# Redistribution of the weight sum-of-squares quarters between the scalar and vector engines in the prologue

A Trainium2 kernel in raw Bass, reviewed for correctness before it was run.

## The reference

~~~python
import numpy as np
import jax
import jax.numpy as jnp
def _softmax(x, axis=-1):
    return jax.nn.softmax(x, axis=axis)
def _gelu(x):
    return jax.nn.gelu(x, approximate=True)
def _silu(x):
    return jax.nn.silu(x)
def _sigmoid(x):
    return jax.nn.sigmoid(x)
def _layernorm(x, axis=-1, eps=1e-05):
    m = jnp.mean(x, axis=axis, keepdims=True)
    v = jnp.var(x, axis=axis, keepdims=True)
    return (x - m) / jnp.sqrt(v + eps)
def _scatter_add(tgt, idx, src, axis=0):
    return tgt.at[idx].add(src)
def _segment_sum(src, seg, n):
    return jax.ops.segment_sum(src, seg, n)
kernel_name = 'mk_metaformer_d1_conv_nchw2048_r4_c02cf1'
def setup_inputs(seed: int=0):
    np.random.seed(seed)
    _w = jnp.asarray
    def _rec_inputs():
        import jax
        import jax.numpy as jnp
        _gk = jax.random.key(seed)
        x = -0.0002221 + 1 * jax.random.normal(jax.random.fold_in(_gk, 1), (16, 512, 24, 8), jnp.float32)
        return x
    x = _rec_inputs()
    def _L0_conv_setup():
        import jax, jax.numpy as jnp
        from jax import lax
        import numpy as np
        B, C, H, W = (16, 512, 24, 8)
        CR = C // 8
        key = jax.random.key(seed)
        k1, k2, k3, k4 = jax.random.split(key, 4)
        x = jax.random.normal(k1, (B, C, H, W), dtype=jnp.float32)
        fc1_w = jax.random.normal(k2, (CR, C), dtype=jnp.float32) * (1.0 / np.sqrt(C))
        fc2_w = jax.random.normal(k3, (C, CR), dtype=jnp.float32) * (1.0 / np.sqrt(CR))
        sa_w = jax.random.normal(k4, (1, 2, 7, 7), dtype=jnp.float32) * 0.1
        return {'x': x, 'fc1_w': fc1_w, 'fc2_w': fc2_w, 'sa_w': sa_w}
    _L0_conv_all = _L0_conv_setup()
    _L0_conv_in = {k: v for k, v in _L0_conv_all.items() if k in ('fc1_w', 'fc2_w', 'sa_w')}
    del _L0_conv_all
    def _L0_ffn_setup():
        import jax, jax.numpy as jnp
        import numpy as np
        EPS = 1e-05
        def _bitlinear(x, w):
            rms = jax.lax.rsqrt(jnp.maximum(jnp.mean(w * w), EPS))
            w_quant = jnp.clip(jnp.round(w * rms), -1.0, 1.0) / rms
            w_quant = jax.lax.stop_gradient(w_quant - w) + w
            scale = 127.0 / jnp.maximum(jnp.max(jnp.abs(x), axis=-1, keepdims=True), EPS)
            x_quant = jnp.clip(jnp.round(x * scale), -128.0, 127.0) / scale
            x_quant = jax.lax.stop_gradient(x_quant - x) + x
            return jnp.einsum('bsd,fd->bsf', x_quant, w_quant)
        key = jax.random.key(seed)
        k1, k2, k3 = jax.random.split(key, 3)
        n_embd, d_ff = (512, 2048)
        B, S = (4, 512)
        x = jax.random.normal(k1, (B, S, n_embd), dtype=jnp.float32)
        w1 = jax.random.normal(k2, (d_ff, n_embd), dtype=jnp.float32) * 0.02
        w2 = jax.random.normal(k3, (n_embd, d_ff), dtype=jnp.float32) * 0.02
        return {'x': x, 'w1': w1, 'w2': w2}
    _L0_ffn_all = _L0_ffn_setup()
    _L0_ffn_in = {k: v for k, v in _L0_ffn_all.items() if k in ('w1', 'w2')}
    del _L0_ffn_all
    return {'x': x, 'L0_conv_fc1_w': _L0_conv_in['fc1_w'], 'L0_conv_fc2_w': _L0_conv_in['fc2_w'], 'L0_conv_sa_w': _L0_conv_in['sa_w'], 'L0_ffn_w1': _L0_ffn_in['w1'], 'L0_ffn_w2': _L0_ffn_in['w2']}
def reference(x, L0_conv_fc1_w, L0_conv_fc2_w, L0_conv_sa_w, L0_ffn_w1, L0_ffn_w2):
    import jax
    import jax.numpy as jnp
    def _L0_conv_ref(x, fc1_w, fc2_w, sa_w):
        import jax, jax.numpy as jnp
        from jax import lax
        import numpy as np
        B, C, H, W = (16, 512, 24, 8)
        CR = C // 8
        avg = jnp.mean(x, axis=(2, 3))
        mx = jnp.max(x, axis=(2, 3))
        def mlp(v):
            return jax.nn.relu(v @ fc1_w.T) @ fc2_w.T
        ca = jax.nn.sigmoid(mlp(avg) + mlp(mx))
        x = x * ca[:, :, None, None]
        avg_s = jnp.mean(x, axis=1, keepdims=True)
        max_s = jnp.max(x, axis=1, keepdims=True)
        s = jnp.concatenate([avg_s, max_s], axis=1)
        s = lax.conv_general_dilated(s, sa_w, window_strides=(1, 1), padding=[(3, 3), (3, 3)], dimension_numbers=('NCHW', 'OIHW', 'NCHW'))
        return x * jax.nn.sigmoid(s)
    def _L0_ffn_ref(x, w1, w2):
        import jax, jax.numpy as jnp
        import numpy as np
        EPS = 1e-05
        def _bitlinear(x, w):
            rms = jax.lax.rsqrt(jnp.maximum(jnp.mean(w * w), EPS))
            w_quant = jnp.clip(jnp.round(w * rms), -1.0, 1.0) / rms
            w_quant = jax.lax.stop_gradient(w_quant - w) + w
            scale = 127.0 / jnp.maximum(jnp.max(jnp.abs(x), axis=-1, keepdims=True), EPS)
            x_quant = jnp.clip(jnp.round(x * scale), -128.0, 127.0) / scale
            x_quant = jax.lax.stop_gradient(x_quant - x) + x
            return jnp.einsum('bsd,fd->bsf', x_quant, w_quant)
        h = _bitlinear(x, w1)
        h = jax.nn.gelu(h, approximate=False)
        out = _bitlinear(h, w2)
        return out
    def _gn(v, G=32, eps=1e-05):
        B_, C_, H_, W_ = v.shape
        g = v.reshape(B_, G, C_ // G, H_, W_)
        m = jnp.mean(g, axis=(2, 3, 4), keepdims=True)
        s = jnp.var(g, axis=(2, 3, 4), keepdims=True)
        return ((g - m) / jnp.sqrt(s + eps)).reshape(v.shape)
    def _ln_c(v, eps=1e-06):
        m = jnp.mean(v, axis=1, keepdims=True)
        s = jnp.var(v, axis=1, keepdims=True)
        return (v - m) / jnp.sqrt(s + eps)
    def _ln_t(v, eps=1e-05):
        m = jnp.mean(v, axis=-1, keepdims=True)
        s = jnp.var(v, axis=-1, keepdims=True)
        return (v - m) / jnp.sqrt(s + eps)
    def _to_tokens(v):
        B_, C_, H_, W_ = v.shape
        return v.reshape(B_, C_, H_ * W_).transpose(0, 2, 1)
    def _from_tokens(t, like):
        B_, C_, H_, W_ = like.shape
        return t.transpose(0, 2, 1).reshape(B_, C_, H_, W_)
    x = x + _L0_conv_ref(_ln_c(x), L0_conv_fc1_w, L0_conv_fc2_w, L0_conv_sa_w)
    t = _to_tokens(x)
    t = t + _L0_ffn_ref(_ln_t(t), L0_ffn_w1, L0_ffn_w2)
    x = _from_tokens(t, x)
    return x
_drawn_inputs = setup_inputs
def setup_inputs(seed=0):
    import zlib
    import numpy as np
    out = dict(_drawn_inputs(seed))
    spreads = {}
    factors = {}
    for name, (base, spread) in spreads.items():
        noise = np.random.default_rng([zlib.crc32(name.encode()), seed]).standard_normal(out[name].shape)
        drawn = base * np.exp(spread * noise) if base else spread * noise
        out[name] = jnp.asarray(drawn.astype(out[name].dtype))
    for name, factor in factors.items():
        out[name] = (out[name] * factor).astype(out[name].dtype)
    return out
~~~

## The kernel before

This version passed the check below.

Parts that the change does not touch are left out, as marked.

~~~python
import concourse.bass as bass
from concourse import mybir
from contextlib import ExitStack
def metaformer_kernel(nc, x, fc1_w, fc2_w, sa_w, w1, w2, out):
    f32, f16, bf16 = mybir.dt.float32, mybir.dt.float16, mybir.dt.bfloat16
    ALU, ACT, AX = mybir.AluOpType, mybir.ActivationFunctionType, mybir.AxisListType
    B, C, H, W = x.shape
    F = w1.shape[0]
    J = fc1_w.shape[0]
    KS = sa_w.shape[2]
    HALO = KS // 2
    P = 128
    IMG = H * W
    TOK = 2 * IMG
    NT = TOK // P
    NC = C // P
    NF = F // P
    FB = F // 512
    NP = B // 2
    ROWS = P // W
    SPLIT = IMG - P
    EPS = 1e-5
    LN_EPS1, LN_EPS2 = 1e-6, 1e-5
    F16_ZERO = 1536.0
    MAGIC = 1.5 * 2 ** 23 + 0x6600
    x_v = x.rearrange("b (k p) h w -> b p k (h w)", p=P)
    out_v = out.rearrange("b (k p) h w -> b p k (h w)", p=P)
    ctx = ExitStack()
    with ctx:
        def sb(name, shape, dt=f32):
            return ctx.enter_context(nc.sbuf_tensor(name, shape, dt))
        def pb(name, shape, dt=f32):
            return ctx.enter_context(nc.psum_tensor(name, shape, dt))
        def sem(name):
            return ctx.enter_context(nc.semaphore(name))
        w1_room = sb("w1_room", [P, NF * C])
        w1_raw = w1_room[:, :].rearrange("p (k c) -> p k c", c=C)
        w2_raw = sb("w2_raw", [P, NC, F])
        w1T = sb("w1T", [P, NC, F], f16)
        w2T = sb("w2T", [P, NF, C], f16)
        fc1_raw = sb("fc1_raw", [J, C])
        fc2_raw = sb("fc2_raw", [P, NC, J])
        fc1T = sb("fc1T", [P, NC, J])
        fc2T = sb("fc2T", [J, C])
        w_sq = sb("w_sq", [P, 2, 4])
        w_sum = sb("w_sum", [P, 2])
        w_ms = sb("w_ms", [P, 2])
        w_rms = sb("w_rms", [P, 2])
        w_unit = sb("w_unit", [P, 2])
        inv_n = sb("inv_n", [P, P])
        half_pow = sb("half_pow", [P, NT])
        id32 = sb("id32", [P, P])
        id16 = sb("id16", [P, P], f16)
        idb = sb("idb", [P, P], bf16)
        TAPS = KS * W
        DIAG0 = P
        diagonal = sb("diagonal", [TAPS, DIAG0 + TAPS + P], bf16)
        taps_rev = sb("taps_rev", [TAPS, 2, W])
        taps = sb("taps", [TAPS, 2, W])
        taps_r1 = sb("taps_r1", [TAPS, 2, W])
        taps_split = sb("taps_split", [TAPS, 3, 2, W], bf16)
        band = sb("band", [P, 3, 2, 3 * ROWS, W], bf16)
        band_mid = sb("band_mid", [P, 3, 2, ROWS, W], bf16)
        img_pick = sb("img_pick", [6, TOK], bf16)
        x_in = [sb(f"x_in{i}", [P, NC, TOK]) for i in range(2)]
        xt = [sb(f"xt{i}", [P, NT, C]) for i in range(2)]
        v1 = sb("v1", [P, NT, C])
        pv = [sb(f"pv{i}", [P, NT, C]) for i in range(2)]
        t = [sb(f"t{i}", [P, NT, C]) for i in range(2)]
        cen = [sb(f"cen{i}", [P, C]) for i in range(2)]
        xq = [sb(f"xq{i}", [P, NT, NC, P], f16) for i in range(2)]
        g = [w1_room[:, i * F:(i + 1) * F] for i in range(2)]
        hq = [sb(f"hq{i}", [P, NF, P], f16) for i in range(2)]
        res = [sb(f"res{i}", [P, C]) for i in range(2)]
        out_sb = [w1_room[:, 2 * F + i * NC * TOK:2 * F + (i + 1) * NC * TOK].rearrange("p (k t) -> p k t", k=NC)
                  for i in range(2)]
        junk = sb("junk", [P, F], bf16)
        junk_v = sb("junk_v", [P, F], bf16)
        junk_p = sb("junk_p", [P, C], bf16)
        junk_m = sb("junk_m", [P, 2, IMG], bf16)
        sharp_bias = sb("sharp_bias", [P, 1])
        st1 = sb("st1", [P, NT, 6])
        mv1 = sb("mv1", [P, NT, 2])
        minus_mean = sb("minus_mean", [P, NT])
        ve1 = sb("ve1", [P, NT])
        rs1 = sb("rs1", [P, NT])
        pooled = sb("pooled", [P, NC, 4])
        stat_r1 = sb("stat_r1", [P, NT, 2])
        stat_split = sb("stat_split", [P, NT, 2, 3], bf16)
        conv_sum = sb("conv_sum", [P, NT])
        hid_r = sb("hid_r", [J, 4])
        hid = sb("hid", [J, 2])
        ca_tanh = sb("ca_tanh", [P, NC, 2])
        ca = sb("ca", [P, NC, 2])
        ca_r1 = sb("ca_r1", [P, NC, 2])
        ca_split = sb("ca_split", [P, NC, 2, 3], bf16)
        caT = sb("caT", [6, C], bf16)
        ch_stat = [sb(f"ch_stat{i}", [P, NT, 2]) for i in range(2)]
        sg_tanh = [sb(f"sg_tanh{i}", [P, NT]) for i in range(2)]
        sg = [sb(f"sg{i}", [P, NT]) for i in range(2)]
        st2 = sb("st2", [P, 6])
        mv2 = [sb(f"mv2_{i}", [P, 2]) for i in range(2)]
        ve2 = sb("ve2", [P, 1])
        rs2 = [sb(f"rs2_{i}", [P, 1]) for i in range(2)]
        amax1 = sb("amax1", [P, 1])
        lim1 = sb("lim1", [P, 1])
        rec1 = sb("rec1", [P, 1])
        q1 = [sb(f"q1_{i}", [P, 1]) for i in range(2)]
        s1 = [sb(f"s1_{i}", [P, NT]) for i in range(2)]
        amax2 = sb("amax2", [P, 2])
        lim2 = sb("lim2", [P, 1])
        lim127 = sb("lim127", [P, 1])
        q2 = [sb(f"q2_{i}", [P, 1]) for i in range(2)]
        s2 = [sb(f"s2_{i}", [P, 1]) for i in range(2)]
        ps_h = [pb(f"ps_h{i}", [P, 512]) for i in range(2)]
        ps_t = [pb(f"ps_t{i}", [P, 1024], f16) for i in range(2)]
        ps_o = pb("ps_o", [P, 512])
        front = [pb(f"front{i}", [P, 512]) for i in range(2)]
        small = pb("small", [P, 512])
        front16 = [b[:, :].bitcast(f16) for b in front]
        h_start = [ps_h[0][:, :], ps_h[1][:, :], ps_h[0][:, :], ps_h[1][:, :]]
        h_loop = [ps_h[0][:, :], ps_h[1][:, :], ps_t[1][:, :].bitcast(f32), ps_h[0][:, :]]
        fc1_ps = small[0:J, 16:20]
        fc2_ps = small[:, 32:32 + 2 * NC].rearrange("p (k i) -> p k i", i=2)
        conv_ps = small[:, 48:48 + 3 * NT].rearrange("p (o j) -> p o j", j=3)
        ms_ps = ps_o[:, 4 * P - 2:4 * P]
        ROW_COLS = 3 * 2 * W
        BAND_ROWS = ROWS + 2 * HALO
        PER_BANK = 512 // ROW_COLS
        band_ps = [(0, PER_BANK, ps_h[0][:, 0:PER_BANK * ROW_COLS]),
                   (PER_BANK, PER_BANK, ps_h[1][:, 0:PER_BANK * ROW_COLS]),
                   (2 * PER_BANK, BAND_ROWS - 2 * PER_BANK,
                    small[:, 256:256 + (BAND_ROWS - 2 * PER_BANK) * ROW_COLS])]
        caT_ps = small[:, 128:128 + C // 2].bitcast(bf16)
        x_loaded = [sem(f"x_loaded{i}") for i in range(2)]
        w1_loaded = [sem(f"w1_loaded{i}") for i in range(4)]
        w2_loaded = [sem(f"w2_loaded{i}") for i in range(4)]
        fc_loaded = sem("fc_loaded")
        taps_loaded = sem("taps_loaded")
        out_stored = [sem(f"out_stored{i}") for i in range(2)]
        consts_ready = sem("consts_ready")
        masks_ready = sem("masks_ready")
        taps_zeroed = sem("taps_zeroed")
        band_zeroed = sem("band_zeroed")
        fc_turned = sem("fc_turned")
        fc_ready = sem("fc_ready")
        taps_turned = sem("taps_turned")
        taps_ready = sem("taps_ready")
        w_clipped = sem("w_clipped")
        band_placed = sem("band_placed")
        band_ready = sem("band_ready")
        squares_done = sem("squares_done")
        w_sum_ready = sem("w_sum_ready")
        ms_ready = sem("ms_ready")
        w_ms_ready = sem("w_ms_ready")
        w_rms_ready = sem("w_rms_ready")
        w_even_rounded = sem("w_even_rounded")
        w_odd_rounded = sem("w_odd_rounded")
        w_turned = sem("w_turned")
        w_copied_s = sem("w_copied_s")
        w_copied_v = sem("w_copied_v")
        w_unit_ready = sem("w_unit_ready")
        vector_step = sem("vector_step")
        pool_step = sem("pool_step")
        waits_passed = sem("waits_passed")
        x_turned = sem("x_turned")
        xt_ready = sem("xt_ready")
        stats1_ready = sem("stats1_ready")
        normed = sem("normed")
        v1_turned = sem("v1_turned")
        max_ready = sem("max_ready")
        mean_ready = sem("mean_ready")
        stat_ready = sem("stat_ready")
        conv_sum_ready = sem("conv_sum_ready")
        fc1_done = sem("fc1_done")
        hid_ready = sem("hid_ready")
        fc2_done = sem("fc2_done")
        ca_tanh_ready = sem("ca_tanh_ready")
        ca_ready = sem("ca_ready")
        ca_turned = sem("ca_turned")
        caT_ready = sem("caT_ready")
        ca_spread = sem("ca_spread")
        scaled = sem("scaled")
        summed = sem("summed")
        conv_done = sem("conv_done")
        sg_tanh_ready = sem("sg_tanh_ready")
        stats2_ready = sem("stats2_ready")
        rs2_ready = sem("rs2_ready")
        q1_ready = sem("q1_ready")
        cen_rounded = sem("cen_rounded")
        xq_turned = sem("xq_turned")
        xq_ready = sem("xq_ready")
        h_done = sem("h_done")
        g_ready = sem("g_ready")
        q2_ready = sem("q2_ready")
        g_rounded = sem("g_rounded")
        h_turned = sem("h_turned")
        hq_ready = sem("hq_ready")
        o_done = sem("o_done")
        res_ready = sem("res_ready")
        res_turned = sem("res_turned")
        out_ready = sem("out_ready")
        block = ctx.enter_context(nc.Block())
        class Pair:
            def __init__(self, j, c):
                self.j, self.c, self.par = j, c, c % 2
            def at(self, k, more=0):
                return self.j * (2 * k) + (k * self.c + more)
            def half(self, k, more=0):
                return self.j * k + (k * (self.c // 2) + more)
            def plus(self, d):
                return Pair(self.j, self.c + d)
        class Tile:
            def __init__(self, pair, s):
                self.pair, self.s = pair.plus(s // NT), s % NT
                self.par = (self.pair.par * NT + self.s) % 2
            def at(self, k=1, more=0):
                return self.pair.at(NT * k, self.s * k + more)
        SQUARES_BY_VECTOR = [(2,), (1, 2)]
        BY_VECTOR = [(1, 3), (1, 5)]
        BY_SCALAR = [[n for n in range(8) if n not in BY_VECTOR[k]] for k in range(2)]
        def copied(k, n):
            for semaphore, banks in ((w_copied_v, BY_VECTOR), (w_copied_s, BY_SCALAR)):
                if n in banks[k]:
                    return semaphore, k * len(banks[0]) + banks[k].index(n) + 1
        def wait(eng, semaphore, value):
            if not isinstance(value, int) or value > 0:
                eng.wait_ge(semaphore, value)
        def weight_block(k, n, m):
            return (m // 2, 2 * n + m % 2) if k == 0 else (n // 2, n % 2 * 8 + m)
        def weight_dst(k, n):
            if k == 0:
                return w1T[:, :, 2 * n * P:(2 * n + 2) * P]
            return w2T[:, n % 2 * 8:(n % 2 + 1) * 8, tile_cols(n // 2)]
        def weight_src(k, n):
            return ps_t[n % 2][:, :].rearrange("p (a b) -> p a b", b=2 * P if k == 0 else P)
        def quarter(k, raw, i):
            return raw[:, 4 * i:4 * i + 4, :] if k == 0 else raw[:, i, :]
        OUT_BANK, V1_BANK, XQ_BANK, X_BANK, CA_BANK = [0, 1, 0], [1, 0, 0, 0], [1, 1, 0], [0, 1, 1], [0, 1, 1]
        TURN = 2 * (NT * (7 + 5 + 1) + 9)
        def wait_all(eng, pairs):
            for semaphore, value in pairs:
                wait(eng, semaphore, value)
        def steady(eng):
            eng.sem_inc(waits_passed, 1)
        def low_halves(ap):
            return ap.bitcast(f16).rearrange("p (c two) -> p c two", two=2)[:, :, 0]
        def tile_cols(s):
            return slice(s * P, (s + 1) * P)
        @block.sync
        def _(sp):
            def load_x(pair, source=None):
                wait(sp, x_turned, pair.at(NT, -NT))
                for i in range(2):
                    src = x_v[pair.at(2, i) if source is None else source * 2 + i]
                    sp.dma_start(x_in[pair.par][:, :, i * IMG:(i + 1) * IMG], src).then_inc(x_loaded[pair.par], 16)
            def store_out(pair):
                for i in range(2):
                    wait(sp, out_ready, pair.at(NT, 2 + i))
                    sp.dma_start(out_v[pair.at(2, i)], out_sb[pair.par][:, :, i * IMG:(i + 1) * IMG]).then_inc(out_stored[pair.par], 16)
            for par in range(2):
                sp.sem_inc(out_stored[par], 32)
            sp.wait_ge(taps_zeroed, 1)
            for wi in range(W):
                first = max(0, wi + HALO - (W - 1))
                last = min(KS - 1, wi + HALO)
                slot = (W - 1) - (wi + HALO - first)
                sp.dma_start(taps_rev[wi:TAPS:W, :, slot:slot + last - first + 1],
                             sa_w[0, :, :, first:last + 1].rearrange("c d k -> d c k")).then_inc(taps_loaded, 16)
            w1_v = w1.rearrange("(k p) c -> p k c", p=P)
            w2_v = w2.rearrange("(k p) f -> p k f", p=P)
            for i in range(4):
                sp.dma_start(w1_raw[:, 4 * i:4 * i + 4, :], w1_v[:, 4 * i:4 * i + 4, :]).then_inc(w1_loaded[i], 16)
            load_x(Pair(0, 1))
            for i in range(4):
                sp.dma_start(w2_raw[:, i, :], w2_v[:, i, :]).then_inc(w2_loaded[i], 16)
            load_x(Pair(0, 2))
            with sp.Fori(0, 2) as j:
                load_x(Pair(j, 3))
                store_out(Pair(j, 0))
                load_x(Pair(j, 4))
                store_out(Pair(j, 1))
            load_x(Pair(0, 7))
            store_out(Pair(0, 4))
            load_x(Pair(0, 8), source=NP - 2)
            store_out(Pair(0, 5))
            store_out(Pair(0, 6))
            store_out(Pair(0, 7))
            for par in range(2):
                sp.wait_ge(out_stored[par], 32 * NP // 2 + 32)
        @block.gpsimd
        def _(pool):
            made = [0]
            def step(ins):
                made[0] += 1
                ins.then_inc(pool_step, 1)
            pool.memset(taps_rev[:, :, :], 0.0).then_inc(taps_zeroed, 1)
            for m in (id32, id16, idb):
                step(pool.memset(m[:, :], 0.0))
            step(pool.memset(diagonal[:, :], 0.0))
            step(pool.memset(img_pick[:, :], 1.0))
            step(pool.memset(half_pow[:, :], -0.5))
            pool.wait_ge(pool_step, made[0])
            for m in (id32, id16, idb):
                pool.affine_select(out=m[:, :], in_=m[:, :], compare_op=ALU.not_equal, fill=1.0, base=0,
                                   pattern=[[-1, P]], channel_multiplier=1).then_inc(consts_ready, 1)
            pool.affine_select(out=diagonal[:, :], in_=diagonal[:, :], compare_op=ALU.not_equal, fill=1.0,
                               base=-DIAG0, pattern=[[1, DIAG0 + TAPS + P]],
                               channel_multiplier=-1).then_inc(consts_ready, 1)
            pool.affine_select(out=img_pick[:, 0:IMG], in_=img_pick[:, 0:IMG], compare_op=ALU.is_ge, fill=0.0,
                               base=2, pattern=[[0, IMG]], channel_multiplier=-1).then_inc(consts_ready, 1)
            pool.affine_select(out=img_pick[:, IMG:TOK], in_=img_pick[:, IMG:TOK], compare_op=ALU.is_ge, fill=0.0,
                               base=-3, pattern=[[0, IMG]], channel_multiplier=1).then_inc(consts_ready, 1)
            pool.memset(band[:, :, :, :, :], 0.0).then_inc(band_zeroed, 1)
            pool.memset(band_mid[:, :, :, :, :], 0.0).then_inc(band_zeroed, 1)
            def weight_rms(k):
                pool.wait_ge(w_ms_ready, k + 1)
                pool.tensor_tensor(w_rms[:, k:k + 1], w_ms[:, k:k + 1], half_pow[:, 0:1], ALU.pow).then_inc(w_rms_ready, 1)
            def round_weights(k, raw):
                pool.wait_ge(w_rms_ready, k + 1)
                for i in (1, 3):
                    part = quarter(k, raw, i)
                    pool.tensor_scalar(part, part, w_rms[:, k:k + 1], MAGIC, ALU.mult, ALU.add).then_inc(w_odd_rounded, 1)
            class Chain:
                def __init__(self, done):
                    self.done, self.j, self.turn = done, 0, 0
                def mark(self, ins):
                    self.done += 1
                    ins.then_inc(pool_step, 1)
                def link(self, ins):
                    self.mark(ins)
                    pool.wait_ge(pool_step, self.j * self.turn + self.done)
            chain = Chain(made[0])
            def rstd(out_ap, tmp, var, eps, n, signal):
                steady(pool)
                chain.link(pool.tensor_scalar(tmp, var, eps, 1.0, ALU.add, ALU.mult))
                pool.tensor_tensor(out_ap, tmp, half_pow[:, 0:n], ALU.pow).then_inc(signal, 1)
            def normalise1(pair, *tiles):
                cols = slice(tiles[0], tiles[-1] + 1)
                wait(pool, stats1_ready, pair.at(NT, tiles[-1] + 1))
                steady(pool)
                chain.link(pool.tensor_scalar(ve1[:, cols], mv1[:, cols, 1], LN_EPS1, 1.0, ALU.add, ALU.mult))
                chain.mark(pool.tensor_tensor(rs1[:, cols], ve1[:, cols], half_pow[:, cols], ALU.pow))
                chain.link(pool.tensor_scalar(minus_mean[:, cols], mv1[:, cols, 0], -1.0, 0.0, ALU.mult, ALU.add))
                wait(pool, v1_turned, pair.at(NC))
                wait(pool, scaled, pair.at(NT))
                steady(pool)
                for s in tiles:
                    pool.tensor_scalar(v1[:, s, :], xt[pair.par][:, s, :], minus_mean[:, s:s + 1], rs1[:, s:s + 1],
                                       ALU.add, ALU.mult).then_inc(normed, 1)
            def rstd2(tile):
                wait(pool, stats2_ready, tile.at(1, 1))
                wait(pool, q1_ready, tile.at(1, -1))
                rstd(rs2[tile.par][:, :], ve2[:, :], mv2[tile.par][:, 1:2], LN_EPS2, 1, rs2_ready)
            def round_x(tile):
                wait(pool, q1_ready, tile.at(1, 1))
                c = cen[tile.par]
                steady(pool)
                pool.tensor_scalar(c[:, :], c[:, :], q1[tile.par][:, 0:1], MAGIC, ALU.mult, ALU.add).then_inc(cen_rounded, 1)
            def round_g(tile):
                wait(pool, q2_ready, tile.at(1, 1))
                c = g[tile.par]
                steady(pool)
                pool.tensor_scalar(c[:, :], c[:, :], q2[tile.par][:, 0:1], MAGIC, ALU.mult, ALU.add).then_inc(g_rounded, 1)
            normalise1(Pair(0, 0), 0, 1, 2)
            weight_rms(0)
            round_weights(0, w1_raw)
            normalise1(Pair(0, 1), 0, 1, 2)
            rstd2(Tile(Pair(0, 0), 0))
            round_x(Tile(Pair(0, 0), 0))
            weight_rms(1)
            round_weights(1, w2_raw)
            rstd2(Tile(Pair(0, 0), 1))
            round_x(Tile(Pair(0, 0), 1))
            round_g(Tile(Pair(0, 0), 0))
            rstd2(Tile(Pair(0, 0), 2))
            round_x(Tile(Pair(0, 0), 2))
            round_g(Tile(Pair(0, 0), 1))
            normalise1(Pair(0, 2), 0, 1, 2)
            def body(pair, attend, normalise):
                for s in range(NT):
                    if normalise:
                        rstd2(Tile(pair.plus(1), s))
                        round_x(Tile(pair.plus(1), s))
                    if attend and s == NT - 1:
                        normalise1(pair.plus(3), 0)
                    if normalise or s < NT - 2:
                        round_g(Tile(pair, s + 2))
                if attend:
                    normalise1(pair.plus(3), 1, 2)
            entry = chain.done
            with pool.Fori(0, 3) as j:
                chain.j, chain.turn = j, 2 * (3 + 3 + NT)
                body(Pair(j, 0), True, True)
                body(Pair(j, 1), True, True)
                assert chain.done - entry == chain.turn
            chain.j, chain.done = 0, entry + 3 * chain.turn
            body(Pair(0, 6), False, True)
            body(Pair(0, 7), False, False)
        @block.scalar
        def _(act):
            for i in range(2):
                act.dma_start(x_in[0][:, :, i * IMG:(i + 1) * IMG], x_v[i]).then_inc(x_loaded[0], 16)
            act.dma_start(fc1_raw[:, :], fc1_w).then_inc(fc_loaded, 16)
            act.dma_start(fc2_raw[:, :, :], fc2_w.rearrange("(k p) j -> p k j", p=P)).then_inc(fc_loaded, 16)
            def copy(out_ap, in_ap, signal, func=ACT.Copy, **more):
                act.activation(out_ap, in_ap, func, **more).then_inc(signal, 1)
            def copy_x(tile, bank):
                wait(act, x_turned, tile.at(1, 1))
                wait(act, q1_ready, tile.at(1, 1 - 2 * NT))
                copy(xt[tile.pair.par][:, tile.s, :], front[bank][:, :], xt_ready)
            def token_mean(pair, k, bank):
                wait(act, max_ready, pair.at(NC, k + 1))
                if k == 0:
                    wait(act, fc1_done, pair.at(1))
                for i in range(2):
                    wait(act, mean_ready, pair.at(2 * NC, 2 * k + i - 1))
                    copy(junk_m[:, i, :], front[bank][:, i * IMG:(i + 1) * IMG], mean_ready, scale=1.0 / IMG,
                         accum_out=pooled[:, k, 2 + i:3 + i])
# ... lines 420 to 463 left out
            def squares(k, raw, loaded, turns):
                for turn in turns:
                    i = [i for i in range(4) if i not in SQUARES_BY_VECTOR[k]][turn]
                    act.wait_ge(loaded[i], 16)
                    wait(act, squares_done, 3 * k + turn)
# ... lines 469 to 568 left out
        def _(dve):
# ... lines 570 to 690 left out
            def squares(k, raw, loaded):
                for i in SQUARES_BY_VECTOR[k]:
                    dve.wait_ge(loaded[i], 16)
                    part = quarter(k, raw, i)
# ... lines 695 to 1119 left out
_INS = ["x", "L0_conv_fc1_w", "L0_conv_fc2_w", "L0_conv_sa_w", "L0_ffn_w1", "L0_ffn_w2"]
def kernel(**inputs):
# ... lines 1122 to 1127 left out
    for name in _INS:
        a = _np.ascontiguousarray(inputs[name])
        arrays[f"in_{name}"] = a
        args.append(nc.dram_tensor(f"in_{name}", a.shape, _mybir.dt.from_np(a.dtype), kind="ExternalInput").ap())
    shape = inputs["x"].shape
    args.append(nc.dram_tensor("out_0", shape, _mybir.dt.float32, kind="ExternalOutput").ap())
# ... lines 1134 to 1137 left out
~~~

## The change

The prologue computes the mean square of each FFN weight matrix in four quarters, shared between ScalarE and VectorE. The new table leaves one quarter of each matrix to VectorE: quarter 2 of `w1` and quarter 3 of `w2`. ScalarE is meant to take the other three. This relieves VectorE during the busy prologue and leaves it the last `w2` quarter to arrive.

~~~diff
--- before.py
+++ after.py
@@ -215,9 +215,9 @@
                 self.pair, self.s = pair.plus(s // NT), s % NT
                 self.par = (self.pair.par * NT + self.s) % 2
             def at(self, k=1, more=0):
                 return self.pair.at(NT * k, self.s * k + more)
-        SQUARES_BY_VECTOR = [(2,), (1, 2)]
+        SQUARES_BY_VECTOR = [(2,), (3,)]
         BY_VECTOR = [(1, 3), (1, 5)]
         BY_SCALAR = [[n for n in range(8) if n not in BY_VECTOR[k]] for k in range(2)]
         def copied(k, n):
             for semaphore, banks in ((w_copied_v, BY_VECTOR), (w_copied_s, BY_SCALAR)):
~~~

## The check

The check is the build for the chip, then a run in the instruction-level simulator with its race detector on. The run must end, and the outputs must be finite and agree with the reference within bounds. The ways it can end:

A. it passes
B. a data race: two accesses to the same memory (SBUF, PSUM or DRAM) that nothing orders, a PSUM bank conflict among them
C. a semaphore race: a wait that different increments can meet, or an increment or clear that is not ordered with a wait and can change what the wait sees
D. deadlock or hang: instructions wait on each other for ever, whether the build finds the cycle, the simulator stops, or the run times out
E. NaN or inf turns up in an output or on the way
F. wrong values: finite, but they differ from the reference by more than the check allows
G. a read of memory that was never written or still holds another tile's data, or an access out of bounds
H. the build refuses the kernel: no space, an operand or instruction that the hardware rules do not allow, or a check of the builder such as low-precision accumulation
I. the chip stops the program with an error

## The review, before the run

The edit changes one table, but that table decides who writes `w_sq` and who waits on `w2_loaded`.

**k = 0.** The entry stays `(2,)`. ScalarE's list is `[0, 1, 3]`, turns 0 to 2 wait for 0, 1 and 2, and `squares_done` reaches 3. Unchanged and safe.

**k = 1 before.** VectorE squares quarters 1 and 2. ScalarE's list is `[0, 3]`, so turns 0 and 1 wait for 3 and 4, and the count ends at 5. A turn 2 would index past a two-element list and fail the build. As the old version passed, its calls for `w2` cover exactly turns 0 and 1.

**k = 1 after.** VectorE squares only quarter 3. ScalarE's list grows to `[0, 1, 2]`, so a turn 2 is now needed. The helper does not derive its trips from the list: it runs `for turn in turns`, and `turns` comes from the caller.

The call sites are not shown and the diff does not change them. No count such as `4 - len(SQUARES_BY_VECTOR[k])` appears in the shared definitions. The base in `wait(act, squares_done, 3 * k + turn)` is a literal, which suggests counts written by hand. With the old turns 0 and 1, ScalarE squares quarters 0 and 1, VectorE squares 3, and nobody squares quarter 2.

**`w_sq`.** It is `[P, 2, 4]`, one column per quarter and matrix. The visible gpsimd code never clears it. Three of the four columns for `w2` would be written. The sum feeding `w_sum` would read a fourth that holds the simulator's NaN. This place deserves the least trust.

**`squares_done`.** With the old turns it still ends at 5, so a consumer waiting for 5 is released and reads the hole; no hang hides the fault. If the turns did follow the list, the count would be 6. A literal wait for 5 would then let the sum run beside the third square, which would be a data race.

**`w2_loaded[2]`.** Previously VectorE's `dve.wait_ge(loaded[i], 16)` ordered quarter 2's DMA before later uses. With quarter 2 skipped, neither `squares` helper waits for it. In-place rounding of that even quarter then follows no wait on `w2_loaded[2]`. That rounding comes later than the `w_sq` read, because rounding needs `w_rms`.

**Quarters 1 and 3.** Pool rounds them in place after `pool.wait_ge(w_rms_ready, k + 1)`. ScalarE now waits for the load of 1 and VectorE for 3. Both squares should precede the RMS. Safe.

**Load order and deadlock.** `load_x(Pair(0, 1))` has an `x_turned` target of `NT - NT = 0`, so it does not wait. `load_x(Pair(0, 2))` does wait, but it comes after the `w2` loads. Quarter 3 arriving last costs time and closes no cycle. A hand-written prologue total on `vector_step` could be one too high with one vector square fewer, but such chains appear to count as they build, as Pool's does.

**Scratch.** Every quarter is 2048 elements: four rows of 512 for `w1`, one row of 2048 for `w2`. That fits `junk` and `junk_v`, both `[P, F]`. ScalarE's reuse is ordered by its `squares_done` wait, and VectorE has fewer reuses. Safe.

**Shapes, banks, numerics.** No tensor size, PSUM bank, dtype or instruction form changes. Index 3 is in range for `quarter`, `w2_loaded` and `w_sq`. Complete coverage would change only the engine that accumulates each partial sum, so wrong finite values are unlikely.

The remaining doubt is whether hidden code computes the turns and the final wait. An uncovered column should be met at the first sum over `w2`, as a never-written read that could also be reported simply as NaN.

A 12%, B 12%, C 2%, D 4%, E 24%, F 3%, G 42%, H 1%, I 0%

Forecast: G

## The result

The version read memory that it had not written, or went out of bounds.

~~~text
RuntimeError: Attempt to read data for sbuf tensor w_sq (id: 14) accessed memory that's partially uninitialized
~~~

## The repair

A later version passed the same check. Against the failing version:

~~~diff
--- before.py
+++ after.py
@@ -210,19 +210,19 @@
                 return self.j * k + (k * (self.c // 2) + more)
             def plus(self, d):
                 return Pair(self.j, self.c + d)
         class Tile:
             def __init__(self, pair, s):
                 self.pair, self.s = pair.plus(s // NT), s % NT
                 self.par = (self.pair.par * NT + self.s) % 2
             def at(self, k=1, more=0):
                 return self.pair.at(NT * k, self.s * k + more)
-        SQUARES_BY_VECTOR = [(2,), (3,)]
+        SQUARES_BY_VECTOR = [(1,), (2,3)]
         BY_VECTOR = [(1, 3), (1, 5)]
         BY_SCALAR = [[n for n in range(8) if n not in BY_VECTOR[k]] for k in range(2)]
         def copied(k, n):
             for semaphore, banks in ((w_copied_v, BY_VECTOR), (w_copied_s, BY_SCALAR)):
                 if n in banks[k]:
                     return semaphore, k * len(banks[0]) + banks[k].index(n) + 1
         def wait(eng, semaphore, value):
             if not isinstance(value, int) or value > 0:
                 eng.wait_ge(semaphore, value)
~~~

## Why

**The fault.** The change alters the second entry of `SQUARES_BY_VECTOR` from `(1, 2)` to `(3,)`. VectorE follows that table directly: its helper runs `for i in SQUARES_BY_VECTOR[k]:`, so for `w2` it now squares one quarter instead of two.

ScalarE does not follow the table alone. It runs `for turn in turns:` and maps each turn through `[i for i in range(4) if i not in SQUARES_BY_VECTOR[k]][turn]`. The table decides which quarter a turn means; the caller decides how many turns there are. The change touches no caller.

**The arithmetic for `k = 1`.** Before, the ScalarE list was `[0, 3]`. A turn 2 would have raised an index error while the kernel was being built, and that version passed, so its `w2` turns were at most 0 and 1.

After the change the list is `[0, 1, 2]`. The same two turns pick quarters 0 and 1, and VectorE picks 3. Quarter 2 goes to nobody. `w_sq` is `[P, 2, 4]`, so one of the four `w2` columns is never written, and the simulator reports `w_sq` as "partially uninitialized" when it is read.

For `k = 0` the entry is `(2,)` in both versions, so that half is as it was in the passing version.

**Why nothing hangs.** Two ScalarE turns still bring `squares_done` from 3 to 5, by the base in `wait(act, squares_done, 3 * k + turn)`. The count therefore shows no gap to whatever waits on it. The increment itself and VectorE's own order are in lines not printed.

**The repair.** Its one changed line has two parts. The second entry becomes `(2,3)`: VectorE takes two quarters again, the ScalarE list is `[0, 1]`, and turns 0 and 1 cover both. All four columns are written, so this is a cure and not a silenced check. It also brings back a VectorE wait on `w2_loaded[2]`, which the failing version lost together with that quarter.

The first entry goes from `(2,)` to `(1,)`. Its length stays one and coverage stays complete, with ScalarE taking `[0, 2, 3]`. It should have nothing to do with this fault, but no run tries it apart. By the same arithmetic, changing only the second entry should suffice (not run), and so should keeping `(3,)`, adding a ScalarE turn 2 for `w2` and raising any later `squares_done` count that depends on it (not run).

**What is not settled.** The calls of ScalarE's `squares` and the line that sums `w_sq` are not printed, and the message names neither a column nor an instruction. If the turns were computed from the table, all quarters would be squared, and a sum released one increment too early could give the same message. The literal `3 * k` and a repair that restores the length of two fit both readings, but the first needs fewer assumptions.

## On a chip

It would do harm on a chip too: the `w2` mean square would take in whatever the unwritten `w_sq` column holds, and even a zero there would lose a quarter of the sum, raising `w_rms` by about 15 percent if the quarters are alike, and so changing the rounding of `w2`. This rests on the code and on the reading that a quarter is skipped; nothing shown says what unwritten SBUF holds on a chip.

## The review in hindsight

The review was right, in both the letter and the tensor. The deciding step was to see that "The helper does not derive its trips from the list: it runs `for turn in turns`", and to use the old version's pass as evidence about hidden callers, since a turn 2 on `[0, 3]` would have failed the build. From there it counted that "nobody squares quarter 2" and noted that `squares_done` still ends at 5, which spoke against a hang.

One alternative was classed too narrowly. For turns that follow the list it foresaw a sum running "beside the third square, which would be a data race". Such an early sum would also read a column not yet written, so the same message could come from that path, and the two readings cannot be told apart by the letter.

## What to carry to other kernels

When a table divides work between two engines, check that each engine's trip count comes from the table. If one side loops over the table and the other over turns passed in by a caller, shortening an entry while the caller's turns stay the same drops work even though the index lists still cover everything. List the parts each engine really takes, and check that every column of the shared result has a writer. A semaphore that still reaches its old total does not show that all the work was done.
